# Recommendation head: per-tile embedding and MLP pipeline in place of tile pairs, with a reordered PE prologue and a new bias staging shape

A Trainium2 kernel in raw Bass, reviewed for correctness before it was run.

## The reference

~~~python
import numpy as np
import jax
import jax.numpy as jnp
def _softmax(x, axis=-1):
    return jax.nn.softmax(x, axis=axis)
def _gelu(x):
    return jax.nn.gelu(x, approximate=True)
def _silu(x):
    return jax.nn.silu(x)
def _sigmoid(x):
    return jax.nn.sigmoid(x)
def _layernorm(x, axis=-1, eps=1e-05):
    m = jnp.mean(x, axis=axis, keepdims=True)
    v = jnp.var(x, axis=axis, keepdims=True)
    return (x - m) / jnp.sqrt(v + eps)
def _scatter_add(tgt, idx, src, axis=0):
    return tgt.at[idx].add(src)
def _segment_sum(src, seg, n):
    return jax.ops.segment_sum(src, seg, n)
kernel_name = 'mk_rec_standalone_d1_rec_r8_ae1365'
def setup_inputs(seed: int=0):
    np.random.seed(seed)
    _w = jnp.asarray
    def _rec_inputs():
        import jax
        import jax.numpy as jnp
        _rk = jax.random.key(seed)
        r_interactions = jnp.stack([jax.random.randint(jax.random.fold_in(jax.random.fold_in(_rk, 1), 0), (2048,), 1, 9997, jnp.int32), jax.random.randint(jax.random.fold_in(jax.random.fold_in(_rk, 1), 1), (2048,), 7, 1250, jnp.int32)], axis=1)
        return r_interactions
    r_interactions = _rec_inputs()
    def _L0_rec_setup():
        import jax, jax.numpy as jnp
        import numpy as np
        NUM_USERS = 12500
        NUM_ITEMS = 1250
        USER_DIM = 32
        ITEM_DIM = 32
        H1 = 128
        H2 = 128
        BATCH = 512
        key = jax.random.key(seed)
        ks = jax.random.split(key, 10)
        interactions = jax.random.randint(ks[0], (BATCH, 2), 0, NUM_ITEMS, dtype=jnp.int64)
        users_emb_w = jax.random.normal(ks[1], (NUM_USERS, USER_DIM), dtype=jnp.float32)
        items_emb_w = jax.random.normal(ks[2], (NUM_ITEMS, ITEM_DIM), dtype=jnp.float32)
        d_in = USER_DIM + ITEM_DIM
        w1 = jax.random.normal(ks[3], (H1, d_in), dtype=jnp.float32) / np.sqrt(d_in)
        b1 = jnp.zeros((H1,), dtype=jnp.float32)
        w2 = jax.random.normal(ks[4], (H2, H1), dtype=jnp.float32) / np.sqrt(H1)
        b2 = jnp.zeros((H2,), dtype=jnp.float32)
        head_in = NUM_ITEMS + H2
        w_head = jax.random.normal(ks[5], (NUM_ITEMS, head_in), dtype=jnp.float32) / np.sqrt(head_in)
        b_head = jnp.zeros((NUM_ITEMS,), dtype=jnp.float32)
        return {'interactions': interactions, 'users_emb_w': users_emb_w, 'items_emb_w': items_emb_w, 'w1': w1, 'b1': b1, 'w2': w2, 'b2': b2, 'w_head': w_head, 'b_head': b_head}
    _L0_rec_all = _L0_rec_setup()
    _L0_rec_in = {k: v for k, v in _L0_rec_all.items() if k in ('users_emb_w', 'items_emb_w', 'w1', 'b1', 'w2', 'b2', 'w_head', 'b_head')}
    del _L0_rec_all
    return {'r_interactions': r_interactions, 'L0_rec_users_emb_w': _L0_rec_in['users_emb_w'], 'L0_rec_items_emb_w': _L0_rec_in['items_emb_w'], 'L0_rec_w1': _L0_rec_in['w1'], 'L0_rec_b1': _L0_rec_in['b1'], 'L0_rec_w2': _L0_rec_in['w2'], 'L0_rec_b2': _L0_rec_in['b2'], 'L0_rec_w_head': _L0_rec_in['w_head'], 'L0_rec_b_head': _L0_rec_in['b_head']}
def reference(r_interactions, L0_rec_users_emb_w, L0_rec_items_emb_w, L0_rec_w1, L0_rec_b1, L0_rec_w2, L0_rec_b2, L0_rec_w_head, L0_rec_b_head):
    import jax
    import jax.numpy as jnp
    def _L0_rec_ref(interactions, users_emb_w, items_emb_w, w1, b1, w2, b2, w_head, b_head):
        import jax, jax.numpy as jnp
        import numpy as np
        NUM_USERS = 12500
        NUM_ITEMS = 1250
        USER_DIM = 32
        ITEM_DIM = 32
        H1 = 128
        H2 = 128
        BATCH = 512
        users = interactions[:, 0]
        items = interactions[:, 1]
        all_embed = jnp.concatenate([users_emb_w[users], items_emb_w[items]], axis=1)
        h = jax.nn.relu(all_embed @ w1.T + b1)
        h = jax.nn.relu(h @ w2.T + b2)
        cross = jax.nn.one_hot(items, NUM_ITEMS, dtype=h.dtype)
        head_in = jnp.concatenate([cross, h], axis=1)
        return jax.nn.sigmoid(head_in @ w_head.T + b_head)
    y = _L0_rec_ref(r_interactions, L0_rec_users_emb_w, L0_rec_items_emb_w, L0_rec_w1, L0_rec_b1, L0_rec_w2, L0_rec_b2, L0_rec_w_head, L0_rec_b_head)
    return y
_drawn_inputs = setup_inputs
def setup_inputs(seed=0):
    import zlib
    import numpy as np
    out = dict(_drawn_inputs(seed))
    spreads = {'L0_rec_b1': (0.0, 0.8), 'L0_rec_b2': (0.0, 0.762), 'L0_rec_b_head': (0.0, 0.1)}
    factors = {}
    for name, (base, spread) in spreads.items():
        noise = np.random.default_rng([zlib.crc32(name.encode()), seed]).standard_normal(out[name].shape)
        drawn = base * np.exp(spread * noise) if base else spread * noise
        out[name] = jnp.asarray(drawn.astype(out[name].dtype))
    for name, factor in factors.items():
        out[name] = (out[name] * factor).astype(out[name].dtype)
    return out
~~~

## The kernel before

This version passed the check below.

~~~python
from contextlib import ExitStack
import concourse.bass as bass
from concourse import mybir
P = 128
BANK = 512
SLOTS = 2
IN_FLIGHT = 4
PAIR = 2
WARM = 6
ALU = mybir.AluOpType
ACT = mybir.ActivationFunctionType
F32 = mybir.dt.float32
F32R = mybir.dt.float32r
I32 = mybir.dt.int32
def rec_head_kernel(nc, pairs, user_rows, item_rows, w1T, b1, w2T, b2, w_hiddenT, b_head, out):
    B = pairs.shape[0]
    UD = user_rows.shape[1]
    K1, H1 = w1T.shape
    H2, N = w_hiddenT.shape
    ID = K1 - UD
    ITEM_ROW = ID + N
    ROW = UD + ITEM_ROW
    TILES = B // P
    LAST = TILES - 1
    BP = 125
    BC = N // BP
    chunks = [(c, min(BANK, N - c)) for c in range(0, N, BANK)]
    BANKS = len(chunks)
    assert B % P == 0 and H1 == P and H2 == P and 2 * K1 == P and item_rows.shape[1] == ITEM_ROW
    assert BP * BC == N and TILES > IN_FLIGHT and TILES % PAIR == 0
    groups = [(0, 1), (1, 1)] + [(t, PAIR) for t in range(PAIR, TILES, PAIR)]
    GROUPS = len(groups)
    pairs_v = pairs.rearrange("(p t) c -> p (t c)", p=P)
    out_v = out.rearrange("(p t) n -> p (t n)", p=P)
    bias_v = b_head.rearrange("(p c) -> p c", p=BP)
    with ExitStack() as ctx:
        def sb(name, shape, dt):
            return ctx.enter_context(nc.sbuf_tensor(name, shape, dt))
        def psum(name, shape, dt):
            return ctx.enter_context(nc.psum_tensor(name, shape, dt))
        def sem(name):
            return ctx.enter_context(nc.semaphore(name))
        rows = sb("rows", [P, TILES * ROW], F32)
        idx = sb("idx", [P, TILES * 2], I32)
        ident = sb("ident", [P, P], F32)
        w1T_f = sb("w1T_f", [2 * K1, H1], F32)
        w1T_hi = sb("w1T_hi", [2 * K1, H1], F32R)
        w1T_lo = sb("w1T_lo", [2 * K1, H1], F32R)
        w2T_sb = sb("w2T_sb", [H1, H2], F32)
        b1_sb = sb("b1_sb", [H1, 1], F32)
        b2_sb = sb("b2_sb", [H2, 1], F32)
        w_hid_f = sb("w_hid_f", [H2, N], F32)
        w_hid_hi = sb("w_hid_hi", [H2, N], F32R)
        w_hid_lo = sb("w_hid_lo", [H2, N], F32R)
        bias_f = sb("bias_f", [BP, BC], F32)
        bias_hi = sb("bias_hi", [BP, BC], F32R)
        bias_lo = sb("bias_lo", [BP, BC], F32R)
        bias_parts = sb("bias_parts", [P, N], F32R)
        bias_sel = sb("bias_sel", [P, P], F32R)
        warm = sb("warm", [P, 1], F32)
        warm_pe = sb("warm_pe", [P, BANK], F32)
        emb = sb("emb", [P, PAIR * 2 * K1], F32)
        embT = sb("embT", [2 * K1, PAIR * P], F32R)
        h1T = sb("h1T", [H1, PAIR * P], F32)
        h2T_f = sb("h2T_f", [H2, PAIR * P], F32)
        h2T_hi = [sb(f"h2T_hi{s}", [H2, PAIR * P], F32R) for s in range(SLOTS)]
        h2T_lo = [sb(f"h2T_lo{s}", [H2, PAIR * P], F32R) for s in range(SLOTS)]
        acc = [psum(f"acc{s}", [P, BANKS * BANK], F32) for s in range(SLOTS)]
        ps_x = psum("ps_x", [P, BANK], F32)
        ps_h = psum("ps_h", [P, BANK], F32)
        s_idx = sem("s_idx")
        s_w1 = sem("s_w1")
        s_w2 = sem("s_w2")
        s_b12 = sem("s_b12")
        s_hidden = sem("s_hidden")
        s_bhead = sem("s_bhead")
        s_rows = [sem(f"s_rows{t}") for t in range(TILES)]
        s_zero = sem("s_zero")
        s_ident = sem("s_ident")
        s_const = sem("s_const")
        s_warm_pe = sem("s_warm_pe")
        s_hid_hi = sem("s_hid_hi")
        s_hid_lo = sem("s_hid_lo")
        s_bias_split = sem("s_bias_split")
        s_bias_row = sem("s_bias_row")
        s_w1_parts = sem("s_w1_parts")
        s_emb_hi = sem("s_emb_hi")
        s_emb = sem("s_emb")
        s_xT = sem("s_xT")
        s_embT = sem("s_embT")
        s_l1 = sem("s_l1")
        s_h1 = sem("s_h1")
        s_l2 = sem("s_l2")
        s_h2_hi = sem("s_h2_hi")
        s_h2 = sem("s_h2")
        s_h2_lo = sem("s_h2_lo")
        s_acc = sem("s_acc")
        s_sum = sem("s_sum")
        s_prob = sem("s_prob")
        s_out = sem("s_out")
        s_last_acc = sem("s_last_acc")
        s_last_sum = sem("s_last_sum")
        s_last_prob = sem("s_last_prob")
        def embeddings(g):
            first, n = groups[g]
            tiles = rows[:, first * ROW:(first + n) * ROW].rearrange("p (j r) -> p j r", j=n)
            return tiles[:, :, 0:K1]
        def emb_parts(g):
            n = groups[g][1]
            return emb[:, 0:n * 2 * K1].rearrange("p (j s k) -> p j s k", j=n, s=2)
        def logits(t, c=0, n=N):
            return rows[:, t * ROW + K1 + c:t * ROW + K1 + c + n]
        block = ctx.enter_context(nc.Block())
        @block.sync
        def _(sp):
            sp.dma_start(idx[:], pairs_v).then_inc(s_idx, 16)
            sp.dma_start(bias_f[:], bias_v).then_inc(s_bhead, 16)
            for half in range(2):
                sp.dma_start(w1T_f[half * K1:(half + 1) * K1, :], w1T).then_inc(s_w1, 16)
            sp.dma_start(w2T_sb[:], w2T).then_inc(s_w2, 16)
            sp.wait_ge(s_const, 3)
            sp.wait_ge(s_bias_split, 2)
            for r, part in enumerate((bias_hi, bias_lo)):
                sp.dma_start(bias_parts[r:r + 1, :].bitcast(F32).rearrange("a (p c) -> a p c", p=BP),
                             part[:].bitcast(F32)).then_inc(s_bias_row, 16)
            for t in range(LAST):
                sp.wait_ge(s_prob, t + 1)
                sp.dma_start(out_v[:, t * N:(t + 1) * N], logits(t)).then_inc(s_out, 16)
            for i, (c, n) in enumerate(chunks):
                sp.wait_ge(s_last_prob, i + 1)
                sp.dma_start(out_v[:, LAST * N + c:LAST * N + c + n], logits(LAST, c, n)).then_inc(s_out, 16)
            sp.wait_ge(s_out, 16 * (LAST + BANKS))
        @block.gpsimd
        def _(pool):
            nc.gpsimd.memset(ident[:], 0.0).then_inc(s_zero, 1)
            pool.wait_ge(s_zero, 1)
            nc.gpsimd.affine_select(out=ident[:], in_=ident[:], compare_op=ALU.not_equal, fill=1.0, base=0,
                                    pattern=[[-1, P]], channel_multiplier=1).then_inc(s_ident, 1)
            pool.wait_ge(s_idx, 16)
            for t in range(TILES):
                if t >= IN_FLIGHT:
                    pool.wait_ge(s_rows[t - IN_FLIGHT], 32)
                at = t * ROW
                nc.gpsimd.indirect_dma_start(
                    out=rows[:, at + UD:at + ROW], out_offset=None, in_=item_rows,
                    in_offset=bass.IndirectOffsetOnAxis(ap=idx[:, 2 * t + 1:2 * t + 2], axis=0),
                ).then_inc(s_rows[t], 16)
                nc.gpsimd.indirect_dma_start(
                    out=rows[:, at:at + UD], out_offset=None, in_=user_rows,
                    in_offset=bass.IndirectOffsetOnAxis(ap=idx[:, 2 * t:2 * t + 1], axis=0),
                ).then_inc(s_rows[t], 16)
        @block.vector
        def _(dve):
            nc.vector.memset(warm_pe[:], 0.0).then_inc(s_warm_pe, 1)
            nc.vector.memset(warm[:], 0.0).then_inc(s_const, 1)
            nc.vector.memset(bias_sel[:].bitcast(F32), 0.0).then_inc(s_const, 1)
            nc.vector.memset(bias_parts[:].bitcast(F32), 0.0).then_inc(s_const, 1)
            dve.wait_ge(s_const, 3)
            nc.vector.memset(bias_sel[0:2, :].bitcast(F32), 1.0).then_inc(s_const, 1)
            dve.wait_ge(s_bhead, 16)
            nc.vector.tensor_copy(bias_hi[:], bias_f[:]).then_inc(s_bias_split, 1)
            dve.wait_ge(s_bias_split, 1)
            nc.vector.tensor_tensor(bias_lo[:], bias_f[:], bias_hi[:].bitcast(F32),
                                    ALU.subtract).then_inc(s_bias_split, 1)
            dve.wait_ge(s_w1, 32)
            nc.vector.tensor_copy(w1T_hi[:], w1T_f[:]).then_inc(s_w1_parts, 1)
            dve.wait_ge(s_w1_parts, 1)
            nc.vector.tensor_tensor(w1T_lo[:], w1T_f[:], w1T_hi[:].bitcast(F32), ALU.subtract).then_inc(s_w1_parts, 1)
            dve.wait_ge(s_hid_hi, 1)
            nc.vector.tensor_tensor(w_hid_lo[:], w_hid_f[:], w_hid_hi[:].bitcast(F32),
                                    ALU.subtract).then_inc(s_hid_lo, 1)
            def split_emb(g):
                first, n = groups[g]
                for j in range(n):
                    dve.wait_ge(s_rows[first + j], 32)
                if g >= 1:
                    dve.wait_ge(s_xT, g)
                hi = emb_parts(g)[:, :, 0, :]
                lo = emb_parts(g)[:, :, 1, :]
                nc.vector.tensor_copy(hi.bitcast(F32R), embeddings(g)).then_inc(s_emb_hi, 1)
                dve.wait_ge(s_emb_hi, g + 1)
                nc.vector.tensor_tensor(lo, embeddings(g), hi, ALU.subtract).then_inc(s_emb, 1)
            def copy_embT(g):
                cols = groups[g][1] * P
                dve.wait_ge(s_xT, g + 1)
                nc.vector.tensor_copy(embT[:, 0:cols], ps_x[:, 0:cols]).then_inc(s_embT, 1)
            def split_h2(g):
                cols = groups[g][1] * P
                dve.wait_ge(s_h2, g + 1)
                nc.vector.tensor_tensor(h2T_lo[g % SLOTS][:, 0:cols], h2T_f[:, 0:cols],
                                        h2T_hi[g % SLOTS][:, 0:cols].bitcast(F32), ALU.subtract).then_inc(s_h2_lo, 1)
            def add_rows(t):
                dve.wait_ge(s_acc, t + 1)
                nc.vector.tensor_tensor(logits(t), acc[t % SLOTS][:, 0:N], logits(t), ALU.add).then_inc(s_sum, 1)
            split_emb(0)
            copy_embT(0)
            split_emb(1)
            copy_embT(1)
            split_h2(0)
            split_h2(1)
            split_emb(2)
            add_rows(0)
            copy_embT(2)
            split_h2(2)
            split_emb(3)
            add_rows(1)
            for g in range(2, GROUPS):
                t = groups[g][0]
                if t >= 3:
                    add_rows(t - 1)
                if g + 1 < GROUPS:
                    copy_embT(g + 1)
                add_rows(t)
                if g + 1 < GROUPS:
                    split_h2(g + 1)
                if g + 2 < GROUPS:
                    split_emb(g + 2)
            for i, (c, n) in enumerate(chunks):
                dve.wait_ge(s_last_acc, i + 1)
                nc.vector.tensor_tensor(logits(LAST, c, n), acc[LAST % SLOTS][:, c:c + n], logits(LAST, c, n),
                                        ALU.add).then_inc(s_last_sum, 1)
        @block.scalar
        def _(act):
            act.wait_ge(s_idx, 16)
            act.dma_start(w_hid_f[:], w_hiddenT).then_inc(s_hidden, 16)
            act.dma_start(b1_sb[:], b1.rearrange("(p a) -> p a", a=1)).then_inc(s_b12, 16)
            act.dma_start(b2_sb[:], b2.rearrange("(p a) -> p a", a=1)).then_inc(s_b12, 16)
            act.wait_ge(s_const, 1)
            nc.scalar.activation(warm[:], warm[:], ACT.Sigmoid)
            act.wait_ge(s_hidden, 16)
            nc.scalar.activation(w_hid_hi[:], w_hid_f[:], ACT.Copy).then_inc(s_hid_hi, 1)
            def relu_1(g):
                cols = groups[g][1] * P
                act.wait_ge(s_l1, g + 1)
                nc.scalar.activation(h1T[:, 0:cols], ps_h[:, 0:cols], ACT.Relu, bias=b1_sb[:]).then_inc(s_h1, 1)
            def relu_2(g):
                cols = groups[g][1] * P
                l2 = ps_h[:, PAIR * P:PAIR * P + cols]
                act.wait_ge(s_l2, g + 1)
                nc.scalar.activation(h2T_hi[g % SLOTS][:, 0:cols], l2, ACT.Relu, bias=b2_sb[:]).then_inc(s_h2_hi, 1)
                if g >= 1:
                    act.wait_ge(s_h2_lo, g)
                nc.scalar.activation(h2T_f[:, 0:cols], l2, ACT.Relu, bias=b2_sb[:]).then_inc(s_h2, 1)
            def sigmoid(t):
                act.wait_ge(s_sum, t + 1)
                nc.scalar.activation(logits(t), logits(t), ACT.Sigmoid).then_inc(s_prob, 1)
            act.wait_ge(s_b12, 32)
            relu_1(0)
            relu_2(0)
            relu_1(1)
            relu_2(1)
            sigmoid(0)
            relu_1(2)
            relu_2(2)
            sigmoid(1)
            for g in range(2, GROUPS):
                t = groups[g][0]
                if t >= 3:
                    sigmoid(t - 1)
                if g + 1 < GROUPS:
                    relu_1(g + 1)
                    relu_2(g + 1)
                sigmoid(t)
            for i, (c, n) in enumerate(chunks):
                act.wait_ge(s_last_sum, i + 1)
                nc.scalar.activation(logits(LAST, c, n), logits(LAST, c, n), ACT.Sigmoid).then_inc(s_last_prob, 1)
        @block.tensor
        def _(pe):
            def transposes(g):
                pe.wait_ge(s_emb, g + 1)
                for j in range(groups[g][1]):
                    last = nc.tensor.transpose(ps_x[:, j * P:(j + 1) * P], emb[:, j * 2 * K1:(j + 1) * 2 * K1],
                                               ident[:])
                last.then_inc(s_xT, 1)
            def layer_1(g):
                cols = groups[g][1] * P
                pe.wait_ge(s_embT, g + 1)
                if g >= 1:
                    pe.wait_ge(s_h2, g)
                nc.tensor.matmul(ps_h[:, 0:cols], w1T_hi[:], embT[:, 0:cols], start=True, stop=False)
                nc.tensor.matmul(ps_h[:, 0:cols], w1T_lo[:], embT[:, 0:cols], start=False,
                                 stop=True).then_inc(s_l1, 1)
            def layer_2(g):
                cols = groups[g][1] * P
                pe.wait_ge(s_h1, g + 1)
                nc.tensor.matmul(ps_h[:, PAIR * P:PAIR * P + cols], w2T_sb[:], h1T[:, 0:cols],
                                 start=True, stop=True).then_inc(s_l2, 1)
            def one_pass(t, h, w, first, end):
                for c, n in chunks:
                    last = nc.tensor.matmul(acc[t % SLOTS][:, c:c + n], h, w[:, c:c + n], start=first, stop=end)
                return last
            def bias_pass(t):
                if t >= SLOTS:
                    pe.wait_ge(s_sum, t - SLOTS + 1)
                one_pass(t, bias_sel[:], bias_parts, True, False)
            def hi_pass(t, g):
                at = (t - groups[g][0]) * P
                pe.wait_ge(s_h2_hi, g + 1)
                one_pass(t, h2T_hi[g % SLOTS][:, at:at + P], w_hid_hi, False, False)
            def rest(t, g):
                at = (t - groups[g][0]) * P
                one_pass(t, h2T_hi[g % SLOTS][:, at:at + P], w_hid_lo, False, False)
                pe.wait_ge(s_h2_lo, g + 1)
                one_pass(t, h2T_lo[g % SLOTS][:, at:at + P], w_hid_hi, False, True).then_inc(s_acc, 1)
            def last_head(t, g):
                s = t % SLOTS
                at = (t - groups[g][0]) * P
                hi = h2T_hi[g % SLOTS][:, at:at + P]
                lo = h2T_lo[g % SLOTS][:, at:at + P]
                pe.wait_ge(s_sum, t - SLOTS + 1)
                pe.wait_ge(s_h2_hi, g + 1)
                pe.wait_ge(s_h2_lo, g + 1)
                terms = [(bias_sel[:], bias_parts), (hi, w_hid_hi), (hi, w_hid_lo), (lo, w_hid_hi)]
                for c, n in chunks:
                    for k, (h, w) in enumerate(terms):
                        last = nc.tensor.matmul(acc[s][:, c:c + n], h, w[:, c:c + n],
                                                start=(k == 0), stop=(k == len(terms) - 1))
                    last.then_inc(s_last_acc, 1)
            pe.wait_ge(s_warm_pe, 1)
            for _ in range(WARM):
                nc.tensor.matmul(ps_x[:], warm_pe[:, 0:P], warm_pe[:], start=True, stop=True)
            pe.wait_ge(s_ident, 1)
            transposes(0)
            pe.wait_ge(s_w1_parts, 2)
            layer_1(0)
            pe.wait_ge(s_w2, 16)
            layer_2(0)
            transposes(1)
            layer_1(1)
            pe.wait_ge(s_const, 4)
            pe.wait_ge(s_bias_row, 32)
            bias_pass(0)
            pe.wait_ge(s_hid_lo, 1)
            layer_2(1)
            hi_pass(0, 0)
            rest(0, 0)
            bias_pass(1)
            hi_pass(1, 1)
            transposes(2)
            rest(1, 1)
            layer_1(2)
            bias_pass(2)
            layer_2(2)
            for g in range(2, GROUPS):
                t = groups[g][0]
                more = g + 1 < GROUPS
                if t > 2:
                    bias_pass(t)
                if more:
                    transposes(g + 1)
                hi_pass(t, g)
                rest(t, g)
                if more:
                    layer_1(g + 1)
                if more:
                    bias_pass(t + 1)
                    layer_2(g + 1)
                    hi_pass(t + 1, g)
                    rest(t + 1, g)
            last_head(LAST, GROUPS - 1)
def kernel(r_interactions, L0_rec_users_emb_w, L0_rec_items_emb_w, L0_rec_w1, L0_rec_b1, L0_rec_w2, L0_rec_b2,
           L0_rec_w_head, L0_rec_b_head):
    import numpy as np
    import concourse.bacc as bacc
    from concourse.bass_utils import run_bass_kernel_spmd
    n_items = L0_rec_w_head.shape[0]
    head = np.asarray(L0_rec_w_head)
    arrays = {
        "pairs": np.asarray(r_interactions),
        "user_rows": np.asarray(L0_rec_users_emb_w),
        "item_rows": np.concatenate([np.asarray(L0_rec_items_emb_w), head[:, :n_items].T], axis=1),
        "w1T": np.asarray(L0_rec_w1).T,
        "b1": np.asarray(L0_rec_b1),
        "w2T": np.asarray(L0_rec_w2).T,
        "b2": np.asarray(L0_rec_b2),
        "w_hiddenT": head[:, n_items:].T,
        "b_head": np.asarray(L0_rec_b_head),
    }
    arrays = {name: np.ascontiguousarray(a) for name, a in arrays.items()}
    nc = bacc.Bacc("TRN2", target_bir_lowering=False, num_devices=1)
    args = [nc.dram_tensor(name, a.shape, mybir.dt.from_np(a.dtype), kind="ExternalInput").ap()
            for name, a in arrays.items()]
    args.append(nc.dram_tensor("probs", (r_interactions.shape[0], n_items), F32, kind="ExternalOutput").ap())
    rec_head_kernel(nc, *args)
    r = run_bass_kernel_spmd(nc, [arrays], core_ids=[0])
    return r.results[0]["probs"]
~~~

## The change

The kernel gathers user and item rows, runs a two-layer MLP whose first layer has split fp32r operands, and adds the hidden and bias contributions to the gathered head columns before a sigmoid. This version drops the grouping of tiles into pairs, so every stage handles one 128-row tile and each buffer shrinks to one tile's width. The engines' programs become a uniform software pipeline: tile t+2 is transposed and tile t+1 goes through the MLP while tile t's head products accumulate. Bias and head passes fill PE gaps in the prologue, the small bias vectors load first, and the head bias is staged as 10 rows of 125.

~~~diff
--- before.py
+++ after.py
@@ -4,9 +4,8 @@
 P = 128
 BANK = 512
 SLOTS = 2
 IN_FLIGHT = 4
-PAIR = 2
 WARM = 6
 ALU = mybir.AluOpType
 ACT = mybir.ActivationFunctionType
 F32 = mybir.dt.float32
@@ -21,16 +20,14 @@
     ITEM_ROW = ID + N
     ROW = UD + ITEM_ROW
     TILES = B // P
     LAST = TILES - 1
-    BP = 125
+    BP = 10
     BC = N // BP
     chunks = [(c, min(BANK, N - c)) for c in range(0, N, BANK)]
     BANKS = len(chunks)
     assert B % P == 0 and H1 == P and H2 == P and 2 * K1 == P and item_rows.shape[1] == ITEM_ROW
-    assert BP * BC == N and TILES > IN_FLIGHT and TILES % PAIR == 0
-    groups = [(0, 1), (1, 1)] + [(t, PAIR) for t in range(PAIR, TILES, PAIR)]
-    GROUPS = len(groups)
+    assert BP * BC == N and TILES > IN_FLIGHT
     pairs_v = pairs.rearrange("(p t) c -> p (t c)", p=P)
     out_v = out.rearrange("(p t) n -> p (t n)", p=P)
     bias_v = b_head.rearrange("(p c) -> p c", p=BP)
     with ExitStack() as ctx:
@@ -58,14 +55,14 @@
         bias_parts = sb("bias_parts", [P, N], F32R)
         bias_sel = sb("bias_sel", [P, P], F32R)
         warm = sb("warm", [P, 1], F32)
         warm_pe = sb("warm_pe", [P, BANK], F32)
-        emb = sb("emb", [P, PAIR * 2 * K1], F32)
-        embT = sb("embT", [2 * K1, PAIR * P], F32R)
-        h1T = sb("h1T", [H1, PAIR * P], F32)
-        h2T_f = sb("h2T_f", [H2, PAIR * P], F32)
-        h2T_hi = [sb(f"h2T_hi{s}", [H2, PAIR * P], F32R) for s in range(SLOTS)]
-        h2T_lo = [sb(f"h2T_lo{s}", [H2, PAIR * P], F32R) for s in range(SLOTS)]
+        emb = sb("emb", [P, 2 * K1], F32)
+        embT = sb("embT", [2 * K1, P], F32R)
+        h1T = sb("h1T", [H1, P], F32)
+        h2T_f = sb("h2T_f", [H2, P], F32)
+        h2T_hi = [sb(f"h2T_hi{s}", [H2, P], F32R) for s in range(SLOTS)]
+        h2T_lo = [sb(f"h2T_lo{s}", [H2, P], F32R) for s in range(SLOTS)]
         acc = [psum(f"acc{s}", [P, BANKS * BANK], F32) for s in range(SLOTS)]
         ps_x = psum("ps_x", [P, BANK], F32)
         ps_h = psum("ps_h", [P, BANK], F32)
         s_idx = sem("s_idx")
@@ -100,15 +97,10 @@
         s_out = sem("s_out")
         s_last_acc = sem("s_last_acc")
         s_last_sum = sem("s_last_sum")
         s_last_prob = sem("s_last_prob")
-        def embeddings(g):
-            first, n = groups[g]
-            tiles = rows[:, first * ROW:(first + n) * ROW].rearrange("p (j r) -> p j r", j=n)
-            return tiles[:, :, 0:K1]
-        def emb_parts(g):
-            n = groups[g][1]
-            return emb[:, 0:n * 2 * K1].rearrange("p (j s k) -> p j s k", j=n, s=2)
+        def embedding(t):
+            return rows[:, t * ROW:t * ROW + K1]
         def logits(t, c=0, n=N):
             return rows[:, t * ROW + K1 + c:t * ROW + K1 + c + n]
         block = ctx.enter_context(nc.Block())
         @block.sync
@@ -168,149 +160,116 @@
             nc.vector.tensor_tensor(w1T_lo[:], w1T_f[:], w1T_hi[:].bitcast(F32), ALU.subtract).then_inc(s_w1_parts, 1)
             dve.wait_ge(s_hid_hi, 1)
             nc.vector.tensor_tensor(w_hid_lo[:], w_hid_f[:], w_hid_hi[:].bitcast(F32),
                                     ALU.subtract).then_inc(s_hid_lo, 1)
-            def split_emb(g):
-                first, n = groups[g]
-                for j in range(n):
-                    dve.wait_ge(s_rows[first + j], 32)
-                if g >= 1:
-                    dve.wait_ge(s_xT, g)
-                hi = emb_parts(g)[:, :, 0, :]
-                lo = emb_parts(g)[:, :, 1, :]
-                nc.vector.tensor_copy(hi.bitcast(F32R), embeddings(g)).then_inc(s_emb_hi, 1)
-                dve.wait_ge(s_emb_hi, g + 1)
-                nc.vector.tensor_tensor(lo, embeddings(g), hi, ALU.subtract).then_inc(s_emb, 1)
-            def copy_embT(g):
-                cols = groups[g][1] * P
-                dve.wait_ge(s_xT, g + 1)
-                nc.vector.tensor_copy(embT[:, 0:cols], ps_x[:, 0:cols]).then_inc(s_embT, 1)
-            def split_h2(g):
-                cols = groups[g][1] * P
-                dve.wait_ge(s_h2, g + 1)
-                nc.vector.tensor_tensor(h2T_lo[g % SLOTS][:, 0:cols], h2T_f[:, 0:cols],
-                                        h2T_hi[g % SLOTS][:, 0:cols].bitcast(F32), ALU.subtract).then_inc(s_h2_lo, 1)
+            def split_emb(t):
+                dve.wait_ge(s_rows[t], 32)
+                if t >= 1:
+                    dve.wait_ge(s_xT, t)
+                nc.vector.tensor_copy(emb[:, 0:K1].bitcast(F32R), embedding(t)).then_inc(s_emb_hi, 1)
+                dve.wait_ge(s_emb_hi, t + 1)
+                nc.vector.tensor_tensor(emb[:, K1:2 * K1], embedding(t), emb[:, 0:K1], ALU.subtract).then_inc(s_emb, 1)
+            def copy_embT(t):
+                dve.wait_ge(s_xT, t + 1)
+                nc.vector.tensor_copy(embT[:], ps_x[:, 0:P]).then_inc(s_embT, 1)
+            def split_h2(t):
+                dve.wait_ge(s_h2, t + 1)
+                nc.vector.tensor_tensor(h2T_lo[t % SLOTS][:], h2T_f[:], h2T_hi[t % SLOTS][:].bitcast(F32),
+                                        ALU.subtract).then_inc(s_h2_lo, 1)
             def add_rows(t):
                 dve.wait_ge(s_acc, t + 1)
                 nc.vector.tensor_tensor(logits(t), acc[t % SLOTS][:, 0:N], logits(t), ALU.add).then_inc(s_sum, 1)
             split_emb(0)
             copy_embT(0)
             split_emb(1)
             copy_embT(1)
             split_h2(0)
+            split_emb(2)
+            copy_embT(2)
             split_h2(1)
-            split_emb(2)
-            add_rows(0)
-            copy_embT(2)
-            split_h2(2)
-            split_emb(3)
-            add_rows(1)
-            for g in range(2, GROUPS):
-                t = groups[g][0]
-                if t >= 3:
-                    add_rows(t - 1)
-                if g + 1 < GROUPS:
-                    copy_embT(g + 1)
-                add_rows(t)
-                if g + 1 < GROUPS:
-                    split_h2(g + 1)
-                if g + 2 < GROUPS:
-                    split_emb(g + 2)
+            for t in range(1, TILES):
+                add_rows(t - 1)
+                if t + 2 < TILES:
+                    split_emb(t + 2)
+                    copy_embT(t + 2)
+                if t + 1 < TILES:
+                    split_h2(t + 1)
             for i, (c, n) in enumerate(chunks):
                 dve.wait_ge(s_last_acc, i + 1)
                 nc.vector.tensor_tensor(logits(LAST, c, n), acc[LAST % SLOTS][:, c:c + n], logits(LAST, c, n),
                                         ALU.add).then_inc(s_last_sum, 1)
         @block.scalar
         def _(act):
-            act.wait_ge(s_idx, 16)
-            act.dma_start(w_hid_f[:], w_hiddenT).then_inc(s_hidden, 16)
             act.dma_start(b1_sb[:], b1.rearrange("(p a) -> p a", a=1)).then_inc(s_b12, 16)
             act.dma_start(b2_sb[:], b2.rearrange("(p a) -> p a", a=1)).then_inc(s_b12, 16)
+            act.dma_start(w_hid_f[:], w_hiddenT).then_inc(s_hidden, 16)
             act.wait_ge(s_const, 1)
             nc.scalar.activation(warm[:], warm[:], ACT.Sigmoid)
             act.wait_ge(s_hidden, 16)
             nc.scalar.activation(w_hid_hi[:], w_hid_f[:], ACT.Copy).then_inc(s_hid_hi, 1)
-            def relu_1(g):
-                cols = groups[g][1] * P
-                act.wait_ge(s_l1, g + 1)
-                nc.scalar.activation(h1T[:, 0:cols], ps_h[:, 0:cols], ACT.Relu, bias=b1_sb[:]).then_inc(s_h1, 1)
-            def relu_2(g):
-                cols = groups[g][1] * P
-                l2 = ps_h[:, PAIR * P:PAIR * P + cols]
-                act.wait_ge(s_l2, g + 1)
-                nc.scalar.activation(h2T_hi[g % SLOTS][:, 0:cols], l2, ACT.Relu, bias=b2_sb[:]).then_inc(s_h2_hi, 1)
-                if g >= 1:
-                    act.wait_ge(s_h2_lo, g)
-                nc.scalar.activation(h2T_f[:, 0:cols], l2, ACT.Relu, bias=b2_sb[:]).then_inc(s_h2, 1)
+            def relu_1(t):
+                act.wait_ge(s_l1, t + 1)
+                nc.scalar.activation(h1T[:], ps_h[:, 0:P], ACT.Relu, bias=b1_sb[:]).then_inc(s_h1, 1)
+            def relu_2(t):
+                act.wait_ge(s_l2, t + 1)
+                nc.scalar.activation(h2T_hi[t % SLOTS][:], ps_h[:, P:2 * P], ACT.Relu,
+                                     bias=b2_sb[:]).then_inc(s_h2_hi, 1)
+                if t >= 1:
+                    act.wait_ge(s_h2_lo, t)
+                nc.scalar.activation(h2T_f[:], ps_h[:, P:2 * P], ACT.Relu, bias=b2_sb[:]).then_inc(s_h2, 1)
             def sigmoid(t):
                 act.wait_ge(s_sum, t + 1)
                 nc.scalar.activation(logits(t), logits(t), ACT.Sigmoid).then_inc(s_prob, 1)
             act.wait_ge(s_b12, 32)
             relu_1(0)
             relu_2(0)
             relu_1(1)
             relu_2(1)
-            sigmoid(0)
-            relu_1(2)
-            relu_2(2)
-            sigmoid(1)
-            for g in range(2, GROUPS):
-                t = groups[g][0]
-                if t >= 3:
-                    sigmoid(t - 1)
-                if g + 1 < GROUPS:
-                    relu_1(g + 1)
-                    relu_2(g + 1)
-                sigmoid(t)
+            for t in range(1, TILES):
+                if t + 1 < TILES:
+                    relu_1(t + 1)
+                    relu_2(t + 1)
+                sigmoid(t - 1)
             for i, (c, n) in enumerate(chunks):
                 act.wait_ge(s_last_sum, i + 1)
                 nc.scalar.activation(logits(LAST, c, n), logits(LAST, c, n), ACT.Sigmoid).then_inc(s_last_prob, 1)
         @block.tensor
         def _(pe):
-            def transposes(g):
-                pe.wait_ge(s_emb, g + 1)
-                for j in range(groups[g][1]):
-                    last = nc.tensor.transpose(ps_x[:, j * P:(j + 1) * P], emb[:, j * 2 * K1:(j + 1) * 2 * K1],
-                                               ident[:])
-                last.then_inc(s_xT, 1)
-            def layer_1(g):
-                cols = groups[g][1] * P
-                pe.wait_ge(s_embT, g + 1)
-                if g >= 1:
-                    pe.wait_ge(s_h2, g)
-                nc.tensor.matmul(ps_h[:, 0:cols], w1T_hi[:], embT[:, 0:cols], start=True, stop=False)
-                nc.tensor.matmul(ps_h[:, 0:cols], w1T_lo[:], embT[:, 0:cols], start=False,
-                                 stop=True).then_inc(s_l1, 1)
-            def layer_2(g):
-                cols = groups[g][1] * P
-                pe.wait_ge(s_h1, g + 1)
-                nc.tensor.matmul(ps_h[:, PAIR * P:PAIR * P + cols], w2T_sb[:], h1T[:, 0:cols],
-                                 start=True, stop=True).then_inc(s_l2, 1)
+            def transpose(t):
+                pe.wait_ge(s_emb, t + 1)
+                nc.tensor.transpose(ps_x[:, 0:P], emb[:], ident[:]).then_inc(s_xT, 1)
+            def layer_1(t):
+                pe.wait_ge(s_embT, t + 1)
+                if t >= 1:
+                    pe.wait_ge(s_h2, t)
+                nc.tensor.matmul(ps_h[:, 0:P], w1T_hi[:], embT[:], start=True, stop=False)
+                nc.tensor.matmul(ps_h[:, 0:P], w1T_lo[:], embT[:], start=False, stop=True).then_inc(s_l1, 1)
+            def layer_2(t):
+                pe.wait_ge(s_h1, t + 1)
+                nc.tensor.matmul(ps_h[:, P:2 * P], w2T_sb[:], h1T[:], start=True, stop=True).then_inc(s_l2, 1)
             def one_pass(t, h, w, first, end):
                 for c, n in chunks:
                     last = nc.tensor.matmul(acc[t % SLOTS][:, c:c + n], h, w[:, c:c + n], start=first, stop=end)
                 return last
             def bias_pass(t):
                 if t >= SLOTS:
                     pe.wait_ge(s_sum, t - SLOTS + 1)
                 one_pass(t, bias_sel[:], bias_parts, True, False)
-            def hi_pass(t, g):
-                at = (t - groups[g][0]) * P
-                pe.wait_ge(s_h2_hi, g + 1)
-                one_pass(t, h2T_hi[g % SLOTS][:, at:at + P], w_hid_hi, False, False)
-            def rest(t, g):
-                at = (t - groups[g][0]) * P
-                one_pass(t, h2T_hi[g % SLOTS][:, at:at + P], w_hid_lo, False, False)
-                pe.wait_ge(s_h2_lo, g + 1)
-                one_pass(t, h2T_lo[g % SLOTS][:, at:at + P], w_hid_hi, False, True).then_inc(s_acc, 1)
-            def last_head(t, g):
+            def hi_pass(t):
+                pe.wait_ge(s_h2_hi, t + 1)
+                one_pass(t, h2T_hi[t % SLOTS][:], w_hid_hi, False, False)
+            def hi_lo_pass(t):
+                one_pass(t, h2T_hi[t % SLOTS][:], w_hid_lo, False, False)
+            def lo_pass(t):
+                pe.wait_ge(s_h2_lo, t + 1)
+                one_pass(t, h2T_lo[t % SLOTS][:], w_hid_hi, False, True).then_inc(s_acc, 1)
+            def last_head(t):
                 s = t % SLOTS
-                at = (t - groups[g][0]) * P
-                hi = h2T_hi[g % SLOTS][:, at:at + P]
-                lo = h2T_lo[g % SLOTS][:, at:at + P]
+                hi = h2T_hi[s][:]
+                lo = h2T_lo[s][:]
                 pe.wait_ge(s_sum, t - SLOTS + 1)
-                pe.wait_ge(s_h2_hi, g + 1)
-                pe.wait_ge(s_h2_lo, g + 1)
+                pe.wait_ge(s_h2_hi, t + 1)
+                pe.wait_ge(s_h2_lo, t + 1)
                 terms = [(bias_sel[:], bias_parts), (hi, w_hid_hi), (hi, w_hid_lo), (lo, w_hid_hi)]
                 for c, n in chunks:
                     for k, (h, w) in enumerate(terms):
                         last = nc.tensor.matmul(acc[s][:, c:c + n], h, w[:, c:c + n],
@@ -319,46 +278,36 @@
             pe.wait_ge(s_warm_pe, 1)
             for _ in range(WARM):
                 nc.tensor.matmul(ps_x[:], warm_pe[:, 0:P], warm_pe[:], start=True, stop=True)
             pe.wait_ge(s_ident, 1)
-            transposes(0)
-            pe.wait_ge(s_w1_parts, 2)
-            layer_1(0)
-            pe.wait_ge(s_w2, 16)
-            layer_2(0)
-            transposes(1)
-            layer_1(1)
+            transpose(0)
             pe.wait_ge(s_const, 4)
             pe.wait_ge(s_bias_row, 32)
             bias_pass(0)
+            pe.wait_ge(s_w1_parts, 2)
+            layer_1(0)
+            bias_pass(1)
+            pe.wait_ge(s_w2, 16)
+            layer_2(0)
+            transpose(1)
+            hi_pass(0)
+            layer_1(1)
             pe.wait_ge(s_hid_lo, 1)
+            hi_lo_pass(0)
             layer_2(1)
-            hi_pass(0, 0)
-            rest(0, 0)
-            bias_pass(1)
-            hi_pass(1, 1)
-            transposes(2)
-            rest(1, 1)
-            layer_1(2)
-            bias_pass(2)
-            layer_2(2)
-            for g in range(2, GROUPS):
-                t = groups[g][0]
-                more = g + 1 < GROUPS
-                if t > 2:
+            transpose(2)
+            lo_pass(0)
+            for t in range(1, LAST):
+                if t >= SLOTS:
                     bias_pass(t)
-                if more:
-                    transposes(g + 1)
-                hi_pass(t, g)
-                rest(t, g)
-                if more:
-                    layer_1(g + 1)
-                if more:
-                    bias_pass(t + 1)
-                    layer_2(g + 1)
-                    hi_pass(t + 1, g)
-                    rest(t + 1, g)
-            last_head(LAST, GROUPS - 1)
+                layer_1(t + 1)
+                hi_pass(t)
+                layer_2(t + 1)
+                hi_lo_pass(t)
+                if t + 2 < TILES:
+                    transpose(t + 2)
+                lo_pass(t)
+            last_head(LAST)
 def kernel(r_interactions, L0_rec_users_emb_w, L0_rec_items_emb_w, L0_rec_w1, L0_rec_b1, L0_rec_w2, L0_rec_b2,
            L0_rec_w_head, L0_rec_b_head):
     import numpy as np
     import concourse.bacc as bacc
~~~

## The check

The check is the build for the chip, then a run in the instruction-level simulator with its race detector on. The run must end, and the outputs must be finite and agree with the reference within bounds. The ways it can end:

A. it passes
B. a data race: two accesses to the same memory (SBUF, PSUM or DRAM) that nothing orders, a PSUM bank conflict among them
C. a semaphore race: a wait that different increments can meet, or an increment or clear that is not ordered with a wait and can change what the wait sees
D. deadlock or hang: instructions wait on each other for ever, whether the build finds the cycle, the simulator stops, or the run times out
E. NaN or inf turns up in an output or on the way
F. wrong values: finite, but they differ from the reference by more than the check allows
G. a read of memory that was never written or still holds another tile's data, or an access out of bounds
H. the build refuses the kernel: no space, an operand or instruction that the hardware rules do not allow, or a check of the builder such as low-precision accumulation
I. the chip stops the program with an error

## The review, before the run

B = 2048, so TILES = 16 and LAST = 15. N = 1250, with chunks of 512, 512 and 226. PSUM is exactly full: two `acc` tensors of 3 banks each, plus `ps_x` and `ps_h`.

**Least trusted place: `hi_pass(0)` now runs before `pe.wait_ge(s_hid_lo, 1)`.** It reads `w_hid_hi`, which ACT writes, and PE has no direct wait on `s_hid_hi`. DVE executes `dve.wait_ge(s_hid_hi, 1)` before `split_emb(0)`. PE's `transpose(0)` waits for `s_emb` >= 1, which that split raises. The write therefore reaches PE through DVE, ahead of `hi_pass(0)`. `w_hid_lo` is first read in `hi_lo_pass(0)`, after its wait.

**`ps_x` and `embT`.** `transpose(t+2)` follows `layer_1(t+1)`, whose `pe.wait_ge(s_embT, t + 1)` covers the previous copy out of `ps_x`. `copy_embT(t+2)` waits for `s_xT` >= t+3. That increment follows `layer_1(t+1)` in PE order, so the old `embT` has been consumed. The prologue keeps the same order for tiles 0 to 2.

**`emb`.** `split_emb(t)` waits for `s_xT` >= t before overwriting. The subtract waits on `s_emb_hi` for the copy.

**`ps_h` bank.**
- `layer_2(t)` waits for `s_h1` >= t+1, so `relu_1` has finished reading.
- `layer_1(t)` waits for `s_h2` >= t, so both `relu_2` reads are done.
- PE and ACT never share the bank. `start=True` of one layer clears bits only after the other group is closed.

**`h1T`.** `relu_1(t+1)` follows ACT's wait for `s_l2` >= t+1.

**`h2T_hi`, `h2T_lo`, `h2T_f`.**
- `relu_2(t)` needs `layer_2(t)`, issued in PE trip t-1, after `hi_lo_pass(t-2)` and `lo_pass(t-2)`.
- The DVE reader of the same `h2T_hi` slot is covered because `relu_2(t-1)` waited for `s_h2_lo` >= t-1.
- `split_h2(t)` overwrites `h2T_lo` only after `s_h2` >= t+1, which is also downstream of `lo_pass(t-2)`.
- `h2T_f` is guarded by `act.wait_ge(s_h2_lo, t)`.

**`acc`.** `bias_pass(1)` runs early into a separate, unused slot, and the loop skips it through `if t >= SLOTS`. Later trips wait for `s_sum` >= t-1, which means `add_rows(t-2)` is done. `last_head(15)` waits for 14, which is `add_rows(13)`, the last reader of slot 1. Each bank receives `start=True` once per tile, followed by three accumulating passes.

**Counts.**
- Transposes: 0, 1, 2, then 3..15.
- `layer_1` and `layer_2`: 0, 1, then 2..15.
- `split_emb` and `copy_embT`: 0..2, then 3..15. `split_h2`: 0, 1, then 2..15.
- `lo_pass`, `add_rows` and `sigmoid`: 0..14 each. The last tile uses the `s_last_*` chain, three increments against three waits.
- `s_out` ends at 16·(15+3), which the final wait requires.

**Deadlock.** In PE trip t, `layer_1(t+1)` needs `copy_embT(t+1)` from DVE trip t-1, which needs `transpose(t+1)` from PE trip t-1. `transpose(t+2)` needs DVE trip t's `split_emb(t+2)`. That sits behind `add_rows(t-1)`, whose `s_acc` came from `lo_pass(t-1)` in the previous PE trip. ACT's `sigmoid(t-2)` before `relu_1(t+1)` needs only `add_rows(t-2)`. No edge points forward, and the first trips check out individually.

**Bias staging.** 10·125 = 1250. The source is [10, 125] and the destination row views as [1, 10, 125], so flat order is preserved. An odd innermost count of 125 is acceptable for an fp32 copy: source and destination counts are equal. Memsets precede the DMA through `s_const` >= 3.

**Reordered ACT loads.** Dropping `act.wait_ge(s_idx, 16)` removes only a scheduling delay. `s_b12` and `s_hidden` still guard their own buffers.

**Leftovers.** No use of `PAIR`, `groups` or `emb_parts` remains. SBUF use falls. The fp32r shapes are 128 columns wide, as the single-tile groups already were. The arithmetic terms are unchanged, so accuracy should be too.

Chances: A 90%, B 3%, C 1%, D 2%, E 0.5%, F 1%, G 0.5%, H 1.5%, I 0.5%.
Forecast: A.

## The result

The version passed the check. It also gave the right result on a Trainium2 chip.

## Why

The run shows that the build, the race detector and the numeric comparison all accept this version, and that the chip gave the right result. No run with a part left out is shown. The reasons below come from the code, and each slip named is not run.

**`w_hid_hi` and the earlier `hi_pass(0)`.** In the old prologue `pe.wait_ge(s_hid_lo, 1)` stood ahead of the first head pass. Now it stands after `hi_pass(0)`. ACT's Copy raises `s_hid_hi`, and DVE executes `dve.wait_ge(s_hid_hi, 1)` before `split_emb(0)`. That split raises `s_emb`, for which PE's `transpose(0)` waits. PE also waits for `copy_embT(0)` in `layer_1(0)` and for `split_emb(1)` in `transpose(1)` before `hi_pass(0)`, so moving the DVE wait below `split_emb(1)` would cut every such chain through DVE. What remained would be ACT's own order before `relu_1(0)` raises `s_h1` and `relu_2(0)` raises `s_h2_hi`.

**`embT`, one buffer for every tile.** `copy_embT(t+2)` waits only for `s_xT` to reach t+3. It protects the unread tile because PE issues `transpose(t+2)` after `layer_1(t+1)`, and matmuls complete in program order. The prologue does the same with `layer_1(0)`, `transpose(1)`, `layer_1(1)`, `transpose(2)`. If a transpose were moved ahead of the previous layer 1, DVE could overwrite `embT` before PE read it.

**The `ps_h` bank.** Both layers share one bank. `layer_2(t)` waits for `s_h1` at t+1, so `relu_1(t)` has read. `layer_1(t)` uses `pe.wait_ge(s_h2, t)`, which the second ReLU of the previous tile raises. Waiting on `s_h2_hi` instead would leave that second read open to a PE write in the same bank.

**`acc`.** `bias_pass(t)` waits for `s_sum` at t-1, so `add_rows(t-2)` has finished with the slot. `bias_pass(1)` has no wait, but slot 1 is unused then, and `if t >= SLOTS` keeps the loop from repeating it. A second order also exists: `transpose(t+1)`, earlier on PE, needs `split_emb(t+1)`, which follows `add_rows(t-2)` on DVE. The direct wait means nothing has to rest on that.

**`h2T_hi`, `h2T_lo`, `h2T_f`.** `relu_2(t)` starts only after `layer_2(t)`, which PE issues after the last pass of tile t-2, the previous user of the slot. `act.wait_ge(s_h2_lo, t)` protects the single `h2T_f`.

**Progress.** In PE's loop body `transpose(t+2)` stands before `lo_pass(t)`. In DVE's body `add_rows(t-1)` stands before `split_emb(t+2)`. DVE therefore waits for a pass that PE issued one trip earlier, or in the prologue for t = 1. Had DVE called `add_rows(t)` there, it would wait for `lo_pass(t)`. PE would meanwhile stand at the earlier `transpose(t+2)`, waiting for the split behind that add, and neither could move.

**Counts and values.** With 16 tiles, `s_acc`, `s_sum` and `s_prob` each reach 15, and the `s_last_*` semaphores reach 3. `s_out` reaches 16·18 = 288, as its wait asks. The bias has 10·125 = 1250 elements in unchanged flat order. The head keeps the same four terms in the same order.

The evidence does not settle which of two redundant orders the detector relied on, nor whether the change made the kernel faster.

## On a chip

A simulator pass does not sample the chip's timing: the Trainium skill's page "PSUM — Partial Sum Buffer" says two engines in one bank and quadrant at once raise an error and mostly give wrong data, so the waits around `ps_x`, `ps_h` and `acc` must hold at any speed. That page also says the accumulate bits persist from earlier kernels; the code closes this by opening every accumulation group with `start=True`. The chip run shown gave the right result, but it does not cover every timing.

## The review in hindsight

The forecast was right. The deciding step was to single out `hi_pass(0)` standing before `pe.wait_ge(s_hid_lo, 1)` and to follow the write onward: "The write therefore reaches PE through DVE, ahead of `hi_pass(0)`." The absence of a direct wait on `s_hid_hi` could have been taken for a race. The deadlock paragraph also held, because it named the trip in which each producer stands.

One loose reason under a right conclusion: "An odd innermost count of 125 is acceptable for an fp32 copy: source and destination counts are equal". Counts that are even, or odd and equal, are a condition for a faster VectorE mode; an odd count is not a matter of legality. They could bear on the speed of the VectorE `tensor_copy` into `bias_hi`, but not on the staging DMA, which does not run on VectorE. The flat-order argument, 10·125 = 1250 in the same sequence, is what supports the staging DMA.

## What to carry to other kernels

When a pass is moved ahead of a wait in a software pipeline, list every operand it reads and find for each a chain of semaphores back to its writer; the chain may run through a third engine, and then that engine's order of waits carries the proof. For a single buffer guarded by a producer's semaphore, check that the previous reader stands before that producer in program order, in the prologue as well as in the loop. For progress, compare the trip in which each engine waits with the trip in which the other engine signals.
